# A change to a kernel

A Trainium2 kernel in raw Bass. Each change is traced through the code before it is run; then its result is given, and at the end why.

## The inputs

From the reference program:

~~~python
kernel_name = 'mk_decoder_postln_d1_seqx_r4_b80d73'
~~~

The reference program's inputs, by name, type and shape:

~~~text
x: float32 [2, 1024, 256]
ctx_1024: float32 [2, 64, 256]
mask_BxS2_ik0: int32 [2, 64]
L0_attn_qkv_w: float32 [768, 256]
L0_attn_qkv_b: float32 [768]
L0_attn_out_w: float32 [256, 256]
L0_attn_out_b: float32 [256]
L0_xattn_Wq: float32 [256, 256]
L0_xattn_Wk: float32 [256, 256]
L0_xattn_Wv: float32 [256, 256]
L0_xattn_Wo: float32 [256, 256]
L0_ffn_router_w: float32 [256, 16]
L0_ffn_router_b: float32 [16]
L0_ffn_w1: float32 [16, 256, 512]
L0_ffn_b1: float32 [16, 512]
L0_ffn_w2: float32 [16, 512, 256]
L0_ffn_b2: float32 [16, 256]
~~~

## The kernel

This version passes the check below. Parts that the changes do not touch are left out, as marked.

~~~python
from contextlib import ExitStack
import concourse.bass as bass
from concourse import mybir
from concourse.alu_op_type import AluOpType as ALU
F32 = mybir.dt.float32
F32R = mybir.dt.float32r
I32 = mybir.dt.int32
U32 = mybir.dt.uint32
ACT = mybir.ActivationFunctionType
AX = mybir.AxisListType
ds = bass.ds
P = 128
B, S, D = 2, 1024, 256
KD = D // P
NT = B * S // P
TPB = S // P
HEADS, DK, SK = 16, 16, 64
HPC = P // DK
PAIRS = HEADS // 2
VW = DK + 1
LG = PAIRS * 2 * VW
E, K, I = 16, 4, 512
KI = I // P
CAP = B * S
SLOT = 256
RW = D + 16
TOKENS = B * S
LEAST = (TOKENS * K) // SLOT
PAIRS_LEAST = LEAST // 2
PAIRS_MOST = (LEAST + E) // 2
NSTEP = 2 * PAIRS_MOST
SUM_BANKS = 5
EPS = 1e-5
NEG = -10000.0
HIDDEN = NEG * 4.0
POOL_SETUP = 23
TABLE_STEPS = 17
KEEP_OK, VO_OK, SETUP_DVE = 2, 13, 15
RAMP = 3
BIAS = 2
def done(t):
    return t + 1 + BIAS
def freed(t):
    return t + 1
def upto(t, ahead):
    return min(t + ahead, NT - 1) if isinstance(t, int) else t + ahead
def pipeline(eng, n, stages, ramp=None, ramp_steps=0):
    depth = max(skew for skew, _ in stages)
    first = depth + depth % 2 + 2
    pairs = (n - first) // 2
    def static(t):
        for skew, fn in ramp if t < ramp_steps else stages:
            if 0 <= t - skew < n:
                fn(t - skew, (t - skew) % 2, (t - skew) // 2)
    for t in range(first):
        static(t)
    if pairs > 0:
        with eng.Fori(first // 2, first // 2 + pairs) as i:
            for q in range(2):
                for skew, fn in stages:
                    par = (q - skew) % 2
                    half = (q - skew - par) // 2
                    fn(i * 2 + (q - skew), par, i + half)
    for t in range(first + 2 * max(pairs, 0), n + depth):
        static(t)
def pipeline_upto(eng, more, stages):
    depth = max(skew for skew, _ in stages)
    first = depth + depth % 2 + 2
    for t in range(first):
# ... lines 70 to 83 left out
def decoder_layer(nc, x, ctx, mask, qkv_w, qkv_b, out_w, out_b, wq, wk, wv, wo,
                  router_w, router_b, w1, b1, w2, b2, out):
    xg_dram = nc.dram_tensor("expert_rows", [E * CAP + SLOT, RW], F32, kind="Internal").ap()
    sum_dram = nc.dram_tensor("expert_sum", [TOKENS + SLOT, D], F32, kind="Internal").ap()
# ... lines 88 to 91 left out
    with ExitStack() as stack:
        names = []
        def sem(name):
            return stack.enter_context(nc.semaphore(name))
        def count(name):
            s = sem(name)
            names.append(s)
            return s
        def sb(name, shape, dt=F32, where=stack):
            return where.enter_context(nc.sbuf_tensor(name, shape, dt))
        ps = stack.enter_context(nc.psum_tensor("ps", [P, 8, 512], F32))
# ... lines 103 to 128 left out
        def sbe(name, shape, dt=F32):
            return sb(name, shape, dt, early)
        a_h, a_l = sbe("a_h", [P, KD, D], F32R), sbe("a_l", [P, KD, D], F32R)
        wvo_h, wvo_l = sbe("wvo_h", [P, KD, D], F32R), sbe("wvo_l", [P, KD, D], F32R)
# ... lines 133 to 158 left out
        sT_h, sT_l = sbe("sT_h", [P, 2, KD, 2, P], F32R), sbe("sT_l", [P, 2, KD, 2, P], F32R)
        q_h, q_l = sbe("q_h", [P, KD, 2, P], F32R), sbe("q_l", [P, KD, 2, P], F32R)
        prob = sbe("prob", [P, 2, S])
        pT_h, pT_l = sbe("pT_h", [P, TPB, P], F32R), sbe("pT_l", [P, TPB, P], F32R)
        cq = sbe("cq", [P, 2, KD, P])
        cpT = sbe("cpT", [P, PAIRS, P])
        nmax = sbe("nmax", [P, 2])
# ... lines 166 to 192 left out
        def sbs(name, shape, dt=F32):
            return sb(name, shape, dt, setup)
# ... lines 195 to 208 left out
        def sbl(name, shape, dt=F32):
            return sb(name, shape, dt, late)
# ... lines 211 to 251 left out
        vh = count("vh"); vl = count("vl"); xres = count("xres"); xTh = count("xTh"); xTl = count("xTl")
        q_ps = count("q_ps"); qh = count("qh"); ql = count("ql"); s_ps = count("s_ps")
        mx = count("mx"); mxs = count("mxs"); ex = count("ex"); tp = count("tp"); pth = count("pth"); ptl = count("ptl")
# ... lines 255 to 279 left out
        st_o = sem("st_o")
        def mm3(pe, o, ah, al, bh, bl, first, last):
            pe.matmul(o, ah, bh, start=first, stop=False)
            pe.matmul(o, ah, bl, start=False, stop=False)
            return pe.matmul(o, al, bh, start=False, stop=last)
# ... lines 285 to 287 left out
        def _(sp):
# ... lines 289 to 295 left out
            def load_x(t, p, k):
                sp.wait_ge(xT_ps, freed(t))
                sp.wait_ge(xres, freed(t))
                sp.dma_start(x_in[:, p], x_rows[ds(t * 2 * P, 2 * P), :].rearrange("(a p) d -> p a d", p=P)).then_inc(ld_x[p], 16)
            pipeline(sp, NT // 2, [(0, load_x)])
# ... lines 301 to 338 left out
        def _(pool):
# ... lines 340 to 378 left out
            def residual(t, p, k):
                if isinstance(t, int) and t == 0:
                    pool.wait_ge(c_dve, VO_OK)
                pool.wait_ge(ld_x[p], 16 * k + 16)
                pool.tensor_tensor(x_all[:, ds(t * 2, 2), :], x_in[:, p], vo[:].unsqueeze(1).broadcast_to([P, 2, D]), ALU.add).then_inc(xres, 1)
            pipeline(pool, NT // 2, [(0, residual)])
            pool.wait_ge(c_dve, SETUP_DVE)
            kv = 0
            def kv_step(ins, kv):
                ins.then_inc(kv_ok, 1)
                pool.wait_ge(kv_ok, kv + 1)
                return kv + 1
# ... lines 391 to 399 left out
            def root(t, p, k):
                pool.wait_ge(var, done(t))
                pool.tensor_tensor(rstd[:, p:p + 1], ve[:, p:p + 1], mhalf[:], ALU.pow).then_inc(rst, 1)
            def keep_x1(t, p, k):
                pool.wait_ge(x1, done(t))
                pool.tensor_copy(x_all[:, ds(t, 1), :], xs[:, ds(p, 1), :]).then_inc(x1k, 1)
            pipeline(pool, NT, [(0, root), (0, keep_x1)])
            def causal(t, p, k):
                if isinstance(t, int) and t < B:
                    pool.wait_ge(first_ok, t + 1)
                    pool.affine_select(prob[:, p].rearrange("p (h k) -> p h k", k=SK), prob[:, p].rearrange("p (h k) -> p h k", k=SK),
                                       [[0, HEADS], [-1, SK]], ALU.is_ge, HIDDEN, base=0, channel_multiplier=1).then_inc(causal_ok, 1)
            def root2(t, p, k):
                pool.wait_ge(cvar, done(t))
                pool.tensor_tensor(rstd[:, p:p + 1], ve[:, p:p + 1], mhalf[:], ALU.pow).then_inc(crst, 1)
            def dispatch(t, p, k):
                pool.wait_ge(lidx, done(t))
                pool.wait_ge(dest, done(t))
                pool.wait_ge(lw, done(t))
                pool.wait_ge(xdc, done(t))
                pool.sem_inc(passed, 1)
                for r in range(K):
                    pool.indirect_dma_start(
                        out=xg_dram, out_offset=bass.IndirectOffsetOnAxis(ap=idx[:, p, r:r + 1], axis=0),
                        in_=xd[:, p, r], in_offset=None).then_inc(sc_dma[p][r], 16)
            pool.wait_ge(ld_zero, 16 * (E * CAP // (4 * SLOT) + 2))
            pipeline(pool, NT, [(1, causal), (3, root2), (6, dispatch)])
            def split_w2(t, p, k):
                pool.wait_ge(w2h, done(t))
                pool.wait_ge(yps, freed(t))
                pool.tensor_tensor(w2_l[:, p], w2f[:, p], f(w2_h[:, p]), ALU.subtract).then_inc(w2l, 1)
            def results(t, p, k):
                pool.wait_ge(yok, done(t))
                pool.wait_ge(hmrow, done(t))
                if isinstance(t, int) and t == 0:
                    pool.wait_ge(ld_sum, 16 * (NT // 2))
                else:
                    for c in range(2):
                        pool.wait_ge(st_y[1 - p][c], 16 * k + 16 * p)
# ... lines 439 to 452 left out
        def _(pe):
            def turn(bank, w):
                for kc in range(KD):
                    for ko in range(KD):
                        mm = pe.transpose(ps[:, bank, kc * D + ko * P:kc * D + (ko + 1) * P],
                                          w[:, ko, kc * P:(kc + 1) * P], ident[:])
                mm.then_inc(c_pe, 1)
# ... lines 460 to 502 left out
            pe.wait_ge(c_pool, POOL_SETUP)
            def turn_x(t, p, k):
                pe.wait_ge(ld_x[p], 16 * k + 16)
                pe.wait_ge(sTl, freed(t))
                for kc in range(KD):
                    for a in range(2):
                        mm = pe.transpose(ps[:, p, (kc * 2 + a) * P:(kc * 2 + a + 1) * P], x_in[:, p, a, kc * P:(kc + 1) * P], ident[:])
                mm.then_inc(xT_ps, 1)
            def values(t, p, k):
                pe.wait_ge(sTl, done(t))
                pe.wait_ge(sTh, done(t))
                pe.wait_ge(vl, freed(t))
                for a in range(2):
                    for kc in range(KD):
                        mm = mm3(pe, ps[:, 2 + p, a * D:(a + 1) * D], sT_h[:, p, kc, a], sT_l[:, p, kc, a],
                                 wvo_h[:, kc], wvo_l[:, kc], kc == 0, kc == KD - 1)
                mm.then_inc(v_ps, 1)
            pipeline(pe, NT // 2, [(0, turn_x), (1, values)])
            pe.wait_ge(vl, done(NT // 2 - 1))
            pe.wait_ge(vh, done(NT // 2 - 1))
            pe.wait_ge(xTl, done(NT // 2 - 1))
            def query(t, p, k):
                if p:
                    return
                pe.wait_ge(ql, freed(k) + 1)
                for jc in range(KD):
                    for ic in range(KD):
                        mm = mm3(pe, ps[:, 6, jc * 2 * P:(jc + 1) * 2 * P],
                                 a_h[:, ic, jc * P:(jc + 1) * P], a_l[:, ic, jc * P:(jc + 1) * P],
                                 xT_h[:, ic, ds(t * P, 2 * P)], xT_l[:, ic, ds(t * P, 2 * P)], ic == 0, ic == KD - 1)
                mm.then_inc(q_ps, 1)
            def scores(t, p, k):
                pe.wait_ge(ql, done(k))
                pe.wait_ge(qh, done(k))
                pe.wait_ge(ex, freed(t))
                b = t // TPB
                for jc in range(KD):
                    for kh in range(2):
                        mm = mm3(pe, ps[:, 2 * p + kh, :], q_h[:, jc, p], q_l[:, jc, p],
                                 xT_h[:, jc, ds(b * S + kh * 512, 512)], xT_l[:, jc, ds(b * S + kh * 512, 512)],
                                 jc == 0, jc == KD - 1)
                mm.then_inc(s_ps, 1)
            def turn_p(t, p, k):
                pe.wait_ge(ex, done(t))
                pe.wait_ge(ptl, freed(t) + 1)
                for kt in range(TPB):
                    mm = pe.transpose(ps[:, 4 + kt // 4, (kt % 4) * P:(kt % 4 + 1) * P],
                                      prob[:, p, kt * P:(kt + 1) * P], ident[:])
                mm.then_inc(tp, 1)
            def attend(t, p, k):
                pe.wait_ge(ptl, done(t))
                pe.wait_ge(pth, done(t))
                pe.wait_ge(x1c, freed(t) + 1)
                b = t // TPB
                for kt in range(TPB):
                    mm = mm3(pe, ps[:, 7, 0:D], pT_h[:, kt], pT_l[:, kt],
                             v_h[:, ds(b * TPB + kt, 1), :].rearrange("p a d -> p (a d)"),
                             v_l[:, ds(b * TPB + kt, 1), :].rearrange("p a d -> p (a d)"), kt == 0, kt == TPB - 1)
                mm.then_inc(o_ps, 1)
            def turn_x1(t, p, k):
                pe.wait_ge(x1, done(t))
                for kc in range(KD):
                    mm = pe.transpose(ps[:, 7, D + kc * P:D + (kc + 1) * P], xs[:, p, kc * P:(kc + 1) * P], ident[:])
                mm.then_inc(t1, 1)
            def cquery(t, p, k):
                if not (isinstance(t, int) and t == 0):
                    cquery_of(t, p, k)
            def cquery_of(t, p, k):
                pe.wait_ge(cqc, freed(t) + 1)
                if not (isinstance(t, int) and t < 4):
                    pe.wait_ge(x2t, done(t - 4))
                for oc in range(KD):
                    for ic in range(KD):
                        mm = pe.matmul(ps[:, 4, oc * P:(oc + 1) * P], wqT[:, ic, oc * P:(oc + 1) * P],
                                       x1T[:, ic, ds(p * S + k * P, P)], start=ic == 0, stop=ic == KD - 1)
                mm.then_inc(cq_ps, 1)
            def cscores(t, p, k):
                if not (isinstance(t, int) and t == 0):
                    cscores_of(t, p, k)
            def cscores_of(t, p, k):
                pe.wait_ge(cqc, done(t))
                if isinstance(t, int) and 0 < t <= B:
                    pe.wait_ge(first_ok, t)
                else:
                    pe.wait_ge(csub, freed(t) + 1)
                for hc in range(KD):
                    pe.matmul(ps[:, hc], cq[:, p, hc], kb[:, p * KD + hc].rearrange("p h k -> p (h k)"), start=True, stop=False)
                    mm = pe.matmul(ps[:, hc], ones_r[0:1], hide_r[:, p].rearrange("p h k -> p (h k)"), start=False, stop=True)
                mm.then_inc(cs_ps, 1)
            def cturn_p(t, p, k):
                pe.wait_ge(cex, done(t))
                pe.wait_ge(cpc, freed(t) + 1)
                for g in range(PAIRS):
                    mm = pe.transpose(ps[:, 2 + g // 4, (g % 4) * P:(g % 4 + 1) * P],
                                      prob[:, p, g * P:(g + 1) * P], ident[:])
                mm.then_inc(ctp, 1)
            def cattend(t, p, k):
                pe.wait_ge(cpc, done(t))
                pe.wait_ge(co, freed(t) + 1)
                if not (isinstance(t, int) and t < 3):
                    pe.wait_ge(lgb, done(t - 3))
                for g in range(PAIRS):
                    mm = pe.matmul(ps[:, 5, g * 2 * VW:(g + 1) * 2 * VW], cpT[:, g], vb[:, p, g], start=True, stop=True)
                mm.then_inc(co_ps, 1)
            def turn_o(t, p, k):
                pe.wait_ge(co, done(t))
                pe.wait_ge(coc, freed(t) + 1)
                for kc in range(KD):
                    mm = pe.transpose(ps[:, 6, kc * P:(kc + 1) * P], octx[:, p, kc * P:(kc + 1) * P], ident[:])
                mm.then_inc(cot, 1)
            def project(t, p, k):
                pe.wait_ge(coc, done(t))
                pe.wait_ge(cres, freed(t) + 1)
                if not (isinstance(t, int) and t < 4):
                    pe.wait_ge(lcar, done(t - 4))
                for kc in range(KD):
                    mm = pe.matmul(ps[:, 7, 0:D], oT[:, kc], woT[:, kc], start=kc == 0, stop=kc == KD - 1)
                mm.then_inc(cy, 1)
            def turn_x2(t, p, k):
                pe.wait_ge(x2, done(t))
                pe.wait_ge(x2t, freed(t) + 1)
                pe.wait_ge(cqc, done(upto(t, 3)))
                for kc in range(KD):
                    mm = pe.transpose(ps[:, 4, D + kc * P:D + (kc + 1) * P], xs[:, p, kc * P:(kc + 1) * P], ident[:])
                mm.then_inc(t2, 1)
            def logits(t, p, k):
                pe.wait_ge(x2t, done(t))
                pe.wait_ge(lgb, freed(t) + 1)
                pe.wait_ge(co, done(upto(t, 1)))
                for kc in range(KD):
                    mm = pe.matmul(ps[:, 5, LG:LG + E], x2T[:, p, kc], rw[:, kc], start=kc == 0, stop=kc == KD - 1)
                mm.then_inc(lg_ps, 1)
            def positions(t, p, k):
                pe.wait_ge(lmk, done(t))
                pe.wait_ge(lcar, freed(t) + 1)
                pe.wait_ge(cres, done(upto(t, 2)))
                pe.matmul(ps[:, 7, D:D + E], tri_r[:], mk[:, p], start=True, stop=True)
                pe.matmul(ps[:, 7, D + E:D + 2 * E], ones_r[:], mk[:, p], start=True, stop=True).then_inc(pos_ps, 1)
            def last_turn_x1(t, p, k):
                if isinstance(t, int) and t == NT - 1:
                    pe.wait_ge(kv_ok, B * (KD + 4))
                    pe.wait_ge(mask_ok, 4 + B)
                    cquery_of(0, 0, 0)
                    cscores_of(0, 0, 0)
                turn_x1(t, p, k)
            pipeline(pe, NT, [(2, turn_p), (1, scores), (3, last_turn_x1), (0, query), (2, attend)])
            pe.wait_ge(x1c, done(NT - 1))
            pipeline(pe, NT, [(1, cscores), (3, turn_o), (4, turn_x2), (2, cturn_p), (6, positions), (3, project),
                              (0, cquery), (4, logits), (2, cattend)])
            pe.wait_ge(lcar, done(NT - 1))
            pe.wait_ge(csub, done(NT - 1))
            pe.wait_ge(cpc, done(NT - 1))
            pe.wait_ge(cqc, done(NT - 1))
            pe.wait_ge(lgb, done(NT - 1))
            pe.wait_ge(x2t, done(NT - 1))
            pe.wait_ge(ld_b2, 16)
            pe.wait_ge(lsh, done(NT - 1))
            for g in range(NT // 4):
                if g >= 2:
                    pe.wait_ge(sh_act, g - 1)
                for t in range(4 * g, 4 * g + 4):
# ... lines 664 to 677 left out
            def turn_g(t, p, k):
                pe.wait_ge(f_x[p], 16 * k + 16)
                pe.wait_ge(gtl, freed(t))
                for c in range(2):
                    for kc in range(KD):
                        mm = pe.transpose(ps[:, p, kc * SLOT + c * P:kc * SLOT + (c + 1) * P],
                                          xg[:, p, c, kc * P:(kc + 1) * P], ident[:])
                mm.then_inc(gt, 1)
            def up(t, p, k):
                pe.wait_ge(gtl, done(t))
                pe.wait_ge(gth, done(t))
                pe.wait_ge(w1l, done(t))
                pe.wait_ge(gel, freed(t))
                for j in range(KI):
                    for kc in range(KD):
                        mm = mm3(pe, ps[:, 2 + 2 * p + j // 2, (j % 2) * SLOT:(j % 2 + 1) * SLOT],
                                 w1_h[:, p, kc, j::KI], w1_l[:, p, kc, j::KI], gT_h[:, p, kc], gT_l[:, p, kc],
                                 kc == 0, kc == KD - 1)
                mm.then_inc(hps, 1)
            def down(t, p, k):
                pe.wait_ge(hl, done(t))
                pe.wait_ge(hh, done(t))
                pe.wait_ge(w2l, done(t))
                pe.wait_ge(yok, freed(t))
                for c in range(2):
                    for j in range(KI):
                        mm = mm3(pe, ps[:, 6 + p, c * D:(c + 1) * D], h_h[:, p, j, c * P:(c + 1) * P],
                                 h_l[:, p, j, c * P:(c + 1) * P], w2_h[:, p, j], w2_l[:, p, j], j == 0, j == KI - 1)
                mm.then_inc(yps, 1)
# ... lines 707 to 709 left out
        def _(act):
# ... lines 711 to 721 left out
            act.activation(a_h[:].rearrange("p k c -> p (k c)"), ps[:, 6], ACT.Copy).then_inc(c_act, 1)
            act.wait_ge(c_mm, 2)
            act.activation(wvo_h[:].rearrange("p k c -> p (k c)"), ps[:, 7], ACT.Copy).then_inc(c_act, 1)
            act.wait_ge(c_pe, 2)
            act.activation(wqT[:].rearrange("p k c -> p (k c)"), ps[:, 1], ACT.Copy).then_inc(c_act, 1)
            act.wait_ge(c_pe, 5)
            act.activation(woT[:].rearrange("p k c -> p (k c)"), ps[:, 4], ACT.Copy).then_inc(c_act, 1)
            def x_high(t, p, k):
                act.wait_ge(xT_ps, done(t))
                act.wait_ge(v_ps, freed(t))
                act.activation(sT_h[:, p].rearrange("p k a c -> p (k a c)"), ps[:, p], ACT.Copy).then_inc(sTh, 1)
                act.activation(xT_h[:, :, ds(t * 2 * P, 2 * P)], ps[:, p].rearrange("p (k c) -> p k c", k=KD), ACT.Copy).then_inc(xTh, 1)
            def v_high(t, p, k):
                act.wait_ge(v_ps, done(t))
                act.activation(v_h[:, ds(t * 2, 2), :].rearrange("p a d -> p (a d)"), ps[:, 2 + p], ACT.Copy).then_inc(vh, 1)
            pipeline(act, NT // 2, [(0, x_high), (1, v_high)])
            def q_high(t, p, k):
                if p:
                    return
                act.wait_ge(q_ps, done(k))
                act.wait_ge(s_ps, freed(t) + 1)
                for jc in range(KD):
                    ins = act.activation(q_h[:, jc].rearrange("p a c -> p (a c)"), ps[:, 6, jc * 2 * P:(jc + 1) * 2 * P], ACT.Identity,
                                         bias=u[:, jc:jc + 1])
                ins.then_inc(qh, 1)
            def p_high(t, p, k):
                act.wait_ge(tp, done(t))
                act.wait_ge(o_ps, freed(t) + 1)
                act.activation(pT_h[:].rearrange("p k c -> p (k c)"), ps[:, 4:6].rearrange("p b c -> p (b c)"),
                               ACT.Copy).then_inc(pth, 1)
            def exps(t, p, k):
                act.wait_ge(mxs, done(t))
                act.wait_ge(s_ps, done(t))
                act.wait_ge(tp, freed(t))
                act.wait_ge(ri, freed(t))
                act.activation(prob[:, p], ps[:, 2 * p:2 * p + 2].rearrange("p b c -> p (b c)"), ACT.Exp,
                               bias=nmaxs[:, p:p + 1], scale=1.0 / 16.0, accum_out=rsum[:, p:p + 1]).then_inc(ex, 1)
            def x1_turned(t, p, k):
                act.wait_ge(t1, done(t))
                act.activation(x1T[:, :, ds(t * P, P)], ps[:, 7, D:2 * D].rearrange("p (k c) -> p k c", c=P),
                               ACT.Copy).then_inc(x1c, 1)
            def q_out(t, p, k):
                if not (isinstance(t, int) and t == 0):
                    q_copy(t, p, k)
            def q_copy(t, p, k):
                act.wait_ge(cq_ps, done(t))
                act.wait_ge(cs_ps, freed(t))
                act.activation(cq[:, p].rearrange("p k c -> p (k c)"), ps[:, 4, 0:D], ACT.Copy).then_inc(cqc, 1)
            def last_x1_turned(t, p, k):
                if isinstance(t, int) and t == NT - 1:
                    q_copy(0, 0, 0)
                x1_turned(t, p, k)
            pipeline(act, NT, [(2, p_high), (3, last_x1_turned), (0, q_high), (1, exps)])
            def p_out(t, p, k):
                act.wait_ge(ctp, done(t))
                act.wait_ge(co_ps, freed(t) + 1)
                act.activation(cpT[:].rearrange("p k c -> p (k c)"), ps[:, 2:4].rearrange("p b c -> p (b c)"),
                               ACT.Copy).then_inc(cpc, 1)
            def o_out(t, p, k):
                act.wait_ge(cot, done(t))
                act.wait_ge(cy, freed(t) + 1)
                act.activation(oT[:].rearrange("p k c -> p (k c)"), ps[:, 6, 0:D], ACT.Copy).then_inc(coc, 1)
            def cexps(t, p, k):
                act.wait_ge(csub, done(t))
                act.activation(prob[:, p], prob[:, p], ACT.Exp, scale=0.25).then_inc(cex, 1)
            def x2_turned(t, p, k):
                act.wait_ge(t2, done(t))
                act.wait_ge(lg_ps, freed(t))
                act.activation(x2T[:, p].rearrange("p k c -> p (k c)"), ps[:, 4, D:2 * D], ACT.Copy).then_inc(x2t, 1)
            def keep_x2(t, p, k):
                act.wait_ge(x2, done(t))
                act.activation(x_all[:, ds(p * TPB + k, 1), :], xs[:, ds(p, 1), :], ACT.Copy).then_inc(x2k, 1)
            def pack(t, p, k):
                act.wait_ge(x2k, done(t))
                if not (isinstance(t, int) and t < 2):
                    for r in range(K):
                        act.wait_ge(sc_dma[p][r], 16 * k)
                act.sem_inc(passed, 1)
                act.activation(xd[:, p, :, 0:D], x_all[:, ds(p * TPB + k, 1), :].broadcast_to([P, K, D]), ACT.Copy).then_inc(xdc, 1)
            def rexps(t, p, k):
                act.wait_ge(lmx, done(t))
                act.activation(lexp[:, p], lg[:, p], ACT.Exp, bias=lmax[:, p:p + 1], accum_out=lsum[:, p:p + 1]).then_inc(lex, 1)
            pipeline(act, NT, [(3, o_out), (4, x2_turned), (2, p_out), (1, cexps), (0, q_out), (5, pack), (4, keep_x2), (4, rexps)],
                     ramp=[(3, o_out), (4, x2_turned), (2, p_out), (0, q_out), (1, cexps), (5, pack), (4, keep_x2), (4, rexps)], ramp_steps=RAMP)
            for g in range(NT // 4):
                act.wait_ge(sh_pe, g + 1)
# ... lines 808 to 811 left out
            def y_out(t, p, k):
                act.wait_ge(yps, done(t))
                act.wait_ge(hmon, done(t))
                if not (isinstance(t, int) and t < 2):
                    for c in range(2):
                        act.wait_ge(st_y[p][c], 16 * k)
                act.sem_inc(passed, 1)
                for c in range(2):
                    ins = act.activation(yb[:, p, c], ps[:, 6 + p, c * D:(c + 1) * D], ACT.Copy, scale=home_on[:, p, c, 1:2])
                ins.then_inc(yok, 1)
            def g_high(t, p, k):
                act.wait_ge(gt, done(t))
                act.wait_ge(hps, freed(t))
                act.activation(gT_h[:, p].rearrange("p k c -> p (k c)"), ps[:, p], ACT.Copy).then_inc(gth, 1)
            def gelus(t, p, k):
                act.wait_ge(hps, done(t))
                act.wait_ge(f_b1[p], 16 * k + 16)
                act.wait_ge(hl, freed(t))
                act.wait_ge(hh, freed(t))
                for j in range(KI):
                    ins = act.activation(hf[:, p, j], ps[:, 2 + 2 * p + j // 2, (j % 2) * SLOT:(j % 2 + 1) * SLOT],
                                         ACT.Gelu, bias=b1f[:, p, j:j + 1])
                ins.then_inc(gel, 1)
            def h_high(t, p, k):
                act.wait_ge(gel, done(t))
                act.wait_ge(yps, freed(t))
                act.activation(h_h[:, p], hf[:, p], ACT.Copy).then_inc(hh, 1)
# ... lines 839 to 847 left out
        def _(dve):
            n = [0]
            def step(ins):
                n[0] += 1
                ins.then_inc(c_dve, 1)
            def low(o, src, hi):
                step(dve.tensor_tensor(o, src, f(hi), ALU.subtract))
# ... lines 855 to 880 left out
            dve.wait_ge(c_mm, 5)
            step(dve.tensor_copy(v_sb[:].rearrange("p b d -> p (b d)"), ps[:, 2]))
            assert n[0] == SETUP_DVE, n[0]
            dve.wait_ge(c_pool, POOL_SETUP)
            def x_low(t, p, k):
                dve.wait_ge(xTh, done(t))
                dve.wait_ge(v_ps, freed(t))
                dve.tensor_tensor(sT_l[:, p].rearrange("p k a c -> p (k a c)"), ps[:, p], f(sT_h[:, p].rearrange("p k a c -> p (k a c)")),
                                  ALU.subtract).then_inc(sTl, 1)
                dve.wait_ge(sTl, done(t))
                dve.tensor_copy(xT_l[:, :, ds(t * 2 * P, 2 * P)], f(sT_l[:, p].rearrange("p k a c -> p k (a c)"))).then_inc(xTl, 1)
            def v_low(t, p, k):
                dve.wait_ge(vh, done(t))
                dve.tensor_tensor(v_l[:, ds(t * 2, 2), :].rearrange("p a d -> p (a d)"), ps[:, 2 + p],
                                  f(v_h[:, ds(t * 2, 2), :].rearrange("p a d -> p (a d)")), ALU.subtract).then_inc(vl, 1)
            pipeline(dve, NT // 2, [(0, x_low), (1, v_low)])
            def norm(t, p, src, dst, s_in, s_bn, s_ag, s_var, s_rst, s_out):
                dve.wait_ge(s_in, done(t))
                dve.bn_stats(bn[:, p], src).then_inc(s_bn, 1)
                dve.wait_ge(s_bn, done(t))
                dve.sem_inc(passed, 1)
                dve.bn_aggr(mv[:, p], bn[:, p]).then_inc(s_ag, 1)
                dve.wait_ge(s_ag, done(t))
                dve.tensor_scalar(ve[:, p:p + 1], mv[:, p, 1:2], EPS, None, ALU.add).then_inc(s_var, 1)
                dve.wait_ge(s_rst, done(t))
                dve.tensor_scalar(dst, src, mv[:, p, 0:1], rstd[:, p:p + 1], ALU.subtract, ALU.mult).then_inc(s_out, 1)
            dve.wait_ge(xres, done(NT // 2 - 1))
            def row_max(t, p, k):
                dve.wait_ge(s_ps, done(t))
                dve.wait_ge(ex, freed(t))
                dve.tensor_reduce(nmax[:, p:p + 1], ps[:, 2 * p:2 * p + 2].rearrange("p b c -> p (b c)"), AX.X, ALU.max).then_inc(mx, 1)
                dve.wait_ge(mx, done(t))
                dve.tensor_scalar(nmaxs[:, p:p + 1], nmax[:, p:p + 1], -1.0 / 16.0, None, ALU.mult).then_inc(mxs, 1)
            def q_low(t, p, k):
                if p:
                    return
                dve.wait_ge(qh, done(k))
                dve.wait_ge(s_ps, freed(t) + 1)
                for jc in range(KD):
                    ins = dve.scalar_tensor_tensor(q_l[:, jc].rearrange("p a c -> p (a c)"), ps[:, 6, jc * 2 * P:(jc + 1) * 2 * P], u[:, jc:jc + 1],
                                                   f(q_h[:, jc].rearrange("p a c -> p (a c)")), ALU.add, ALU.subtract)
                ins.then_inc(ql, 1)
            def p_low(t, p, k):
                dve.wait_ge(pth, done(t))
                dve.wait_ge(o_ps, freed(t) + 1)
                dve.tensor_tensor(pT_l[:].rearrange(flat), ps[:, 4:6].rearrange("p b c -> p (b c)"), f(pT_h[:].rearrange(flat)),
                                  ALU.subtract).then_inc(ptl, 1)
            def finish(t, p, k):
                dve.wait_ge(ex, done(t))
                dve.reciprocal(rinv[:, p:p + 1], rsum[:, p:p + 1]).then_inc(ri, 1)
                dve.wait_ge(ri, done(t))
                dve.wait_ge(o_ps, done(t))
                dve.scalar_tensor_tensor(yres[:, p], ps[:, 7, 0:D], rinv[:, p:p + 1],
                                         x_all[:, ds(t, 1), :].rearrange("p a d -> p (a d)"), ALU.mult, ALU.add).then_inc(res, 1)
                dve.wait_ge(t1, freed(t))
                dve.wait_ge(x1k, freed(t))
                norm(t, p, yres[:, p], xs[:, p], res, bns, bna, var, rst, x1)
            pipeline(dve, NT, [(3, finish), (2, p_low), (1, row_max), (0, q_low)])
            heads = "p (h k) -> p h k"
            def scored(t, p):
                if isinstance(t, int) and t < B:
                    return prob[:, p].rearrange(heads, k=SK)
                return ps[:, 0:2].rearrange("p b (h k) -> p (b h) k", k=SK)
            def head_max(t, p, k):
                dve.wait_ge(cs_ps, done(t))
                if isinstance(t, int) and t < B:
                    dve.tensor_copy(prob[:, p], ps[:, 0:2].rearrange("p b c -> p (b c)")).then_inc(first_ok, 1)
                    dve.wait_ge(causal_ok, t + 1)
                dve.tensor_reduce(hmax[:, p], scored(t, p), AX.X, ALU.max).then_inc(cmx, 1)
            def sub_max(t, p, k):
                dve.wait_ge(cmx, done(t))
                dve.wait_ge(ctp, freed(t))
                dve.tensor_tensor(prob[:, p].rearrange(heads, k=SK), scored(t, p),
                                  hmax[:, p].unsqueeze(2).broadcast_to([P, HEADS, SK]), ALU.subtract).then_inc(csub, 1)
            pv = ps[:, 5, 0:PAIRS * 2 * VW].rearrange("p (h c) -> p h c", c=VW)
            def head_inv(t, p, k):
                dve.wait_ge(co_ps, done(t))
                dve.reciprocal(hinv[:, p].unsqueeze(2), pv[:, :, DK:VW]).then_inc(cinv, 1)
            def head_norm(t, p, k):
                dve.wait_ge(cinv, done(t))
                dve.wait_ge(cot, freed(t))
                dve.tensor_tensor(octx[:, p].rearrange("p (h d) -> p h d", d=DK), pv[:, :, 0:DK],
                                  hinv[:, p].unsqueeze(2).broadcast_to([P, HEADS, DK]), ALU.mult).then_inc(co, 1)
            def residual2(t, p, k):
                dve.wait_ge(cy, done(t))
                dve.tensor_tensor(yres[:, p], ps[:, 7, 0:D],
                                  x_all[:, ds(p * TPB + k, 1), :].rearrange("p a d -> p (a d)"), ALU.add).then_inc(cres, 1)
            def stats2(t, p, k):
                dve.wait_ge(cres, done(t))
                dve.bn_stats(bn[:, p], yres[:, p]).then_inc(cbns, 1)
            def aggr2(t, p, k):
                dve.wait_ge(cbns, done(t))
                dve.sem_inc(passed, 1)
                dve.bn_aggr(mv[:, p], bn[:, p]).then_inc(cbna, 1)
            def var2(t, p, k):
                dve.wait_ge(cbna, done(t))
                dve.tensor_scalar(ve[:, p:p + 1], mv[:, p, 1:2], EPS, None, ALU.add).then_inc(cvar, 1)
            def norm2(t, p, k):
                dve.wait_ge(crst, done(t))
                dve.wait_ge(t2, freed(t))
                dve.wait_ge(x2k, freed(t))
                dve.tensor_scalar(xs[:, p], yres[:, p], mv[:, p, 0:1], rstd[:, p:p + 1], ALU.subtract, ALU.mult).then_inc(x2, 1)
            def logits_out(t, p, k):
                dve.wait_ge(lg_ps, done(t))
                dve.wait_ge(co_ps, done(upto(t, 2)))
                dve.tensor_tensor(lg[:, p], ps[:, 5, LG:LG + E], rb[:], ALU.add).then_inc(lgb, 1)
            def logits_max(t, p, k):
                dve.wait_ge(lgb, done(t))
                dve.tensor_reduce(lmax[:, p:p + 1], lg[:, p], AX.X, ALU.max, negate=True).then_inc(lmx, 1)
            def router_inv(t, p, k):
                dve.wait_ge(lex, done(t))
                dve.reciprocal(linv[:, p:p + 1], lsum[:, p:p + 1]).then_inc(lin, 1)
            def router_probs(t, p, k):
                dve.wait_ge(lin, done(t))
                dve.tensor_scalar(rp[:, p], lexp[:, p], linv[:, p:p + 1], None, ALU.mult).then_inc(lpr, 1)
            def largest(t, p, k):
                dve.wait_ge(lpr, done(t))
                dve.sem_inc(passed, 1)
                dve.max(mx8[:, p], rp[:, p]).then_inc(l8, 1)
            def chosen(t, p, k):
                dve.wait_ge(l8, done(t))
                dve.sem_inc(passed, 1)
                dve.max_index(ix8[:, p], mx8[:, p], rp[:, p]).then_inc(li8, 1)
                dve.tensor_reduce(wsum[:, p:p + 1], mx8[:, p, 0:K], AX.X, ALU.add).then_inc(lws, 1)
            def chosen_float(t, p, k):
                dve.wait_ge(li8, done(t))
                dve.tensor_copy(ixf[:, p], ix8[:, p, 0:K]).then_inc(lif, 1)
                dve.wait_ge(lws, done(t))
                dve.reciprocal(winv[:, p:p + 1], wsum[:, p:p + 1]).then_inc(lwi, 1)
            def one_hot(t, p, k):
                dve.wait_ge(lif, done(t))
                dve.tensor_tensor(oh[:, p], iota16[:].unsqueeze(1).broadcast_to([P, K, E]),
                                  ixf[:, p].unsqueeze(2).broadcast_to([P, K, E]), ALU.is_equal).then_inc(loh, 1)
            def chosen_mask(t, p, k):
                dve.wait_ge(loh, done(t))
                dve.wait_ge(pos_ps, freed(t))
                with nc.allow_low_precision(reason="a sum of zeros and at most a one is exact"):
                    dve.tensor_reduce(mk[:, p], oh[:, p].rearrange("p r e -> p e r"), AX.X, ALU.add).then_inc(lmk, 1)
            def all_shares(t, p, k):
                dve.wait_ge(lmk, done(t))
                dve.scalar_tensor_tensor(shares[:, ds(p * TPB + k, 1), :].rearrange("p a e -> p (a e)"), rp[:, p], winv[:, p:p + 1],
                                         f(mk[:, p]), ALU.mult, ALU.mult).then_inc(lsh, 1)
            def rows_of(t, p, k):
                dve.wait_ge(pos_ps, done(t))
                dve.wait_ge(cy, done(upto(t, 3)))
                dve.wait_ge(lcar, freed(t) + 1)
                dve.tensor_tensor(pos[:, p], ps[:, 7, D:D + E], carry[:], ALU.add).then_inc(lpos, 1)
            def next_rows(t, p, k):
                dve.wait_ge(pos_ps, done(t))
                dve.tensor_tensor(carry[:], ps[:, 7, D + E:D + 2 * E], carry[:], ALU.add).then_inc(lcar, 1)
            def pick_rows(t, p, k):
                dve.wait_ge(lpos, done(t))
                dve.tensor_tensor(ohp[:, p], oh[:, p], pos[:, p].unsqueeze(1).broadcast_to([P, K, E]), ALU.mult).then_inc(lohp, 1)
            def slots(t, p, k):
                dve.wait_ge(lohp, done(t))
                dve.tensor_reduce(slotf[:, p], ohp[:, p], AX.X, ALU.add).then_inc(lsl, 1)
            def indices(t, p, k):
                dve.wait_ge(lsl, done(t))
                for r in range(K):
                    if not (isinstance(t, int) and t < 2):
                        dve.wait_ge(sc_dma[p][r], 16 * k)
                dve.tensor_copy(idx[:, p], slotf[:, p]).then_inc(lidx, 1)
                dve.tensor_scalar(xd[:, p, :, D], xd[:, p, :, D], float(P), None, ALU.add).then_inc(dest, 1)
                dve.wait_ge(lwi, done(t))
                dve.tensor_scalar(xd[:, p, :, D + 1], mx8[:, p, 0:K], winv[:, p:p + 1], None, ALU.mult).then_inc(lw, 1)
# ... lines 1046 to 1050 left out
            def tstep(ins):
                m[0] += 1
                ins.then_inc(tb_dve, 1)
                dve.wait_ge(tb_dve, m[0])
            NB = CAP // SLOT
# ... lines 1056 to 1083 left out
            def split_w1(t, p, k):
                dve.wait_ge(f_w1[p], 16 * k + 16)
                dve.wait_ge(hps, freed(t))
                dve.tensor_copy(w1_h[:, p], w1f[:, p]).then_inc(w1h, 1)
                dve.wait_ge(w1h, done(t))
                dve.tensor_tensor(w1_l[:, p], w1f[:, p], f(w1_h[:, p]), ALU.subtract).then_inc(w1l, 1)
            def w2_high(t, p, k):
                dve.wait_ge(f_w2[p], 16 * k + 16)
                dve.wait_ge(yps, freed(t))
                dve.tensor_copy(w2_h[:, p], w2f[:, p]).then_inc(w2h, 1)
            def home_in(t, p, k):
                dve.wait_ge(f_x[p], 16 * k + 16)
                dve.wait_ge(hmon, freed(t))
                dve.tensor_copy(home[:, p], xg[:, p, :, D:D + 2]).then_inc(hm, 1)
            def home_further(t, p, k):
                dve.wait_ge(hm, done(t))
                dve.wait_ge(hmrow, freed(t))
                dve.wait_ge(yok, freed(t))
                dve.tensor_copy(home_on[:, p], home[:, p]).then_inc(hmon, 1)
            def g_low(t, p, k):
                dve.wait_ge(gth, done(t))
                dve.wait_ge(hps, freed(t))
                dve.tensor_tensor(gT_l[:, p].rearrange(flat), ps[:, p], f(gT_h[:, p].rearrange(flat)), ALU.subtract).then_inc(gtl, 1)
            def h_low(t, p, k):
                dve.wait_ge(hh, done(t))
                dve.wait_ge(yps, freed(t))
                dve.tensor_tensor(h_l[:, p], hf[:, p], f(h_h[:, p]), ALU.subtract).then_inc(hl, 1)
            def home_rows(t, p, k):
                dve.wait_ge(hmon, done(t))
                if not (isinstance(t, int) and t < 2):
                    for c in range(2):
                        dve.wait_ge(st_y[p][c], 16 * k)
                dve.tensor_copy(home_row[:, p], home_on[:, p, :, 0]).then_inc(hmrow, 1)
# ... lines 1117 to 1119 left out
            def shifts(m):
                dve.wait_ge(erst, m + 1)
                if m >= 2:
                    dve.wait_ge(eo, 2 * m - 2)
                dve.scalar_tensor_tensor(shift[:, m % 2], tmv[:, m % 2, :, 0], -1.0, trstd[:, m % 2], ALU.mult, ALU.mult).then_inc(shift_ok, 1)
# ... lines 1125 to 1140 left out
_INS = ['x', 'ctx_1024', 'mask_BxS2_ik0', 'L0_attn_qkv_w', 'L0_attn_qkv_b', 'L0_attn_out_w', 'L0_attn_out_b',
        'L0_xattn_Wq', 'L0_xattn_Wk', 'L0_xattn_Wv', 'L0_xattn_Wo', 'L0_ffn_router_w', 'L0_ffn_router_b',
        'L0_ffn_w1', 'L0_ffn_b1', 'L0_ffn_w2', 'L0_ffn_b2']
def kernel(**inputs):
# ... lines 1145 to 1149 left out
    for name in _INS:
        a = np.ascontiguousarray(inputs[name])
        arrays[f"in_{name}"] = a
        args.append(nc.dram_tensor(f"in_{name}", a.shape, mybir.dt.from_np(a.dtype), kind="ExternalInput").ap())
    args.append(nc.dram_tensor("out", (B, S, D), F32, kind="ExternalOutput").ap())
# ... lines 1155 to 1158 left out
~~~

## The check

Each version is built for the chip and then run in the instruction-level simulator with its race detector on. The run must end, and the outputs must be finite and agree with the reference within bounds. A version can fail by a data race, a semaphore race, a deadlock, NaN or inf, wrong values, a read of memory that it has not written, or a refusal by the build. The simulator fills memory that was never written with NaN and refuses most reads of bytes that still belong to an earlier tile.

## Change 1, to the kernel above

~~~diff
--- before.py
+++ after.py
@@ -44,6 +44,8 @@
     return t + 1
 def upto(t, ahead):
     return min(t + ahead, NT - 1) if isinstance(t, int) else t + ahead
+def score_bank(t, p):
+    return 4 if isinstance(t, int) and t == 0 else 2 * p
 def pipeline(eng, n, stages, ramp=None, ramp_steps=0):
     depth = max(skew for skew, _ in stages)
     first = depth + depth % 2 + 2
@@ -517,13 +519,10 @@
                         mm = mm3(pe, ps[:, 2 + p, a * D:(a + 1) * D], sT_h[:, p, kc, a], sT_l[:, p, kc, a],
                                  wvo_h[:, kc], wvo_l[:, kc], kc == 0, kc == KD - 1)
                 mm.then_inc(v_ps, 1)
-            pipeline(pe, NT // 2, [(0, turn_x), (1, values)])
-            pe.wait_ge(vl, done(NT // 2 - 1))
-            pe.wait_ge(vh, done(NT // 2 - 1))
-            pe.wait_ge(xTl, done(NT // 2 - 1))
             def query(t, p, k):
-                if p:
-                    return
+                if not p and not (isinstance(t, int) and t == 0):
+                    query_of(t, p, k)
+            def query_of(t, p, k):
                 pe.wait_ge(ql, freed(k) + 1)
                 for jc in range(KD):
                     for ic in range(KD):
@@ -532,16 +531,33 @@
                                  xT_h[:, ic, ds(t * P, 2 * P)], xT_l[:, ic, ds(t * P, 2 * P)], ic == 0, ic == KD - 1)
                 mm.then_inc(q_ps, 1)
             def scores(t, p, k):
+                if not (isinstance(t, int) and t == 0):
+                    scores_of(t, p, k)
+            def scores_of(t, p, k):
                 pe.wait_ge(ql, done(k))
                 pe.wait_ge(qh, done(k))
                 pe.wait_ge(ex, freed(t))
                 b = t // TPB
                 for jc in range(KD):
                     for kh in range(2):
-                        mm = mm3(pe, ps[:, 2 * p + kh, :], q_h[:, jc, p], q_l[:, jc, p],
+                        mm = mm3(pe, ps[:, score_bank(t, p) + kh, :], q_h[:, jc, p], q_l[:, jc, p],
                                  xT_h[:, jc, ds(b * S + kh * 512, 512)], xT_l[:, jc, ds(b * S + kh * 512, 512)],
                                  jc == 0, jc == KD - 1)
                 mm.then_inc(s_ps, 1)
+            def values_and_first(t, p, k):
+                if isinstance(t, int) and t == NT // 2 - 3:
+                    pe.wait_ge(xTh, done(0))
+                    pe.wait_ge(xTl, done(0))
+                    query_of(0, 0, 0)
+                if isinstance(t, int) and t == NT // 2 - 2:
+                    pe.wait_ge(xTh, done(TPB // 2 - 1))
+                    pe.wait_ge(xTl, done(TPB // 2 - 1))
+                    scores_of(0, 0, 0)
+                values(t, p, k)
+            pipeline(pe, NT // 2, [(0, turn_x), (1, values_and_first)])
+            pe.wait_ge(vl, done(NT // 2 - 1))
+            pe.wait_ge(vh, done(NT // 2 - 1))
+            pe.wait_ge(xTl, done(NT // 2 - 1))
             def turn_p(t, p, k):
                 pe.wait_ge(ex, done(t))
                 pe.wait_ge(ptl, freed(t) + 1)
@@ -645,7 +661,8 @@
                     cquery_of(0, 0, 0)
                     cscores_of(0, 0, 0)
                 turn_x1(t, p, k)
-            pipeline(pe, NT, [(2, turn_p), (1, scores), (3, last_turn_x1), (0, query), (2, attend)])
+            pipeline(pe, NT, [(2, turn_p), (1, scores), (3, last_turn_x1), (0, query), (2, attend)],
+                     ramp=[(1, scores), (2, turn_p), (3, last_turn_x1), (0, query), (2, attend)], ramp_steps=3)
             pe.wait_ge(x1c, done(NT - 1))
             pipeline(pe, NT, [(1, cscores), (3, turn_o), (4, turn_x2), (2, cturn_p), (6, positions), (3, project),
                               (0, cquery), (4, logits), (2, cattend)])
@@ -734,16 +751,21 @@
             def v_high(t, p, k):
                 act.wait_ge(v_ps, done(t))
                 act.activation(v_h[:, ds(t * 2, 2), :].rearrange("p a d -> p (a d)"), ps[:, 2 + p], ACT.Copy).then_inc(vh, 1)
-            pipeline(act, NT // 2, [(0, x_high), (1, v_high)])
             def q_high(t, p, k):
-                if p:
-                    return
+                if not p and not (isinstance(t, int) and t == 0):
+                    q_high_of(t, p, k)
+            def q_high_of(t, p, k):
                 act.wait_ge(q_ps, done(k))
                 act.wait_ge(s_ps, freed(t) + 1)
                 for jc in range(KD):
                     ins = act.activation(q_h[:, jc].rearrange("p a c -> p (a c)"), ps[:, 6, jc * 2 * P:(jc + 1) * 2 * P], ACT.Identity,
                                          bias=u[:, jc:jc + 1])
                 ins.then_inc(qh, 1)
+            def v_high_and_first(t, p, k):
+                if isinstance(t, int) and t == NT // 2 - 3:
+                    q_high_of(0, 0, 0)
+                v_high(t, p, k)
+            pipeline(act, NT // 2, [(0, x_high), (1, v_high_and_first)])
             def p_high(t, p, k):
                 act.wait_ge(tp, done(t))
                 act.wait_ge(o_ps, freed(t) + 1)
@@ -754,7 +776,7 @@
                 act.wait_ge(s_ps, done(t))
                 act.wait_ge(tp, freed(t))
                 act.wait_ge(ri, freed(t))
-                act.activation(prob[:, p], ps[:, 2 * p:2 * p + 2].rearrange("p b c -> p (b c)"), ACT.Exp,
+                act.activation(prob[:, p], ps[:, score_bank(t, p):score_bank(t, p) + 2].rearrange("p b c -> p (b c)"), ACT.Exp,
                                bias=nmaxs[:, p:p + 1], scale=1.0 / 16.0, accum_out=rsum[:, p:p + 1]).then_inc(ex, 1)
             def x1_turned(t, p, k):
                 act.wait_ge(t1, done(t))
@@ -893,7 +915,6 @@
                 dve.wait_ge(vh, done(t))
                 dve.tensor_tensor(v_l[:, ds(t * 2, 2), :].rearrange("p a d -> p (a d)"), ps[:, 2 + p],
                                   f(v_h[:, ds(t * 2, 2), :].rearrange("p a d -> p (a d)")), ALU.subtract).then_inc(vl, 1)
-            pipeline(dve, NT // 2, [(0, x_low), (1, v_low)])
             def norm(t, p, src, dst, s_in, s_bn, s_ag, s_var, s_rst, s_out):
                 dve.wait_ge(s_in, done(t))
                 dve.bn_stats(bn[:, p], src).then_inc(s_bn, 1)
@@ -904,22 +925,33 @@
                 dve.tensor_scalar(ve[:, p:p + 1], mv[:, p, 1:2], EPS, None, ALU.add).then_inc(s_var, 1)
                 dve.wait_ge(s_rst, done(t))
                 dve.tensor_scalar(dst, src, mv[:, p, 0:1], rstd[:, p:p + 1], ALU.subtract, ALU.mult).then_inc(s_out, 1)
-            dve.wait_ge(xres, done(NT // 2 - 1))
             def row_max(t, p, k):
+                if not (isinstance(t, int) and t == 0):
+                    row_max_of(t, p, k)
+            def row_max_of(t, p, k):
                 dve.wait_ge(s_ps, done(t))
                 dve.wait_ge(ex, freed(t))
-                dve.tensor_reduce(nmax[:, p:p + 1], ps[:, 2 * p:2 * p + 2].rearrange("p b c -> p (b c)"), AX.X, ALU.max).then_inc(mx, 1)
+                dve.tensor_reduce(nmax[:, p:p + 1], ps[:, score_bank(t, p):score_bank(t, p) + 2].rearrange("p b c -> p (b c)"), AX.X, ALU.max).then_inc(mx, 1)
                 dve.wait_ge(mx, done(t))
                 dve.tensor_scalar(nmaxs[:, p:p + 1], nmax[:, p:p + 1], -1.0 / 16.0, None, ALU.mult).then_inc(mxs, 1)
             def q_low(t, p, k):
-                if p:
-                    return
+                if not p and not (isinstance(t, int) and t == 0):
+                    q_low_of(t, p, k)
+            def q_low_of(t, p, k):
                 dve.wait_ge(qh, done(k))
                 dve.wait_ge(s_ps, freed(t) + 1)
                 for jc in range(KD):
                     ins = dve.scalar_tensor_tensor(q_l[:, jc].rearrange("p a c -> p (a c)"), ps[:, 6, jc * 2 * P:(jc + 1) * 2 * P], u[:, jc:jc + 1],
                                                    f(q_h[:, jc].rearrange("p a c -> p (a c)")), ALU.add, ALU.subtract)
                 ins.then_inc(ql, 1)
+            def v_low_and_first(t, p, k):
+                if isinstance(t, int) and t == NT // 2 - 3:
+                    q_low_of(0, 0, 0)
+                if isinstance(t, int) and t == NT // 2 - 1:
+                    row_max_of(0, 0, 0)
+                v_low(t, p, k)
+            pipeline(dve, NT // 2, [(0, x_low), (1, v_low_and_first)])
+            dve.wait_ge(xres, done(NT // 2 - 1))
             def p_low(t, p, k):
                 dve.wait_ge(pth, done(t))
                 dve.wait_ge(o_ps, freed(t) + 1)
~~~

### Trace

1. Hunks, in order.
- `score_bank(t, p)`: new helper; bank 4 for a static t of 0, otherwise `2 * p`.
- PE query: split into `query`, which skips static t 0, and `query_of`; touches PSUM bank 6, `ql`, `q_ps`. The value pipeline and the three waits on `vl`, `vh`, `xTl` move lower.
- PE scores: split into `scores`/`scores_of`, with score_bank (banks 4 and 5 for t 0); touches `s_ps`, `ex`, `qh`, `ql`.
- `values_and_first`: emits `query_of(0, 0, 0)` at t 5 and `scores_of(0, 0, 0)` at t 6, with waits on `xTh`, `xTl`.
- PE attention pipeline: a ramp of 3 steps with scores ahead of turn_p.
- ACT: `q_high`/`q_high_of`, with `v_high_and_first` emitting at t 5; `exps` reads score_bank.
- DVE: `row_max`/`row_max_of`, `q_low`/`q_low_of`; `v_low_and_first` emits `q_low_of` at t 5 and `row_max_of` at t 7. The wait on `xres` moves after the pipeline.

2. Constants. NT = 2·1024/128 = 16, NT // 2 = 8, TPB = 8. BIAS = 2, `done(t)` = t + 3, `freed(t)` = t + 1. In the passing code `pe.wait_ge(sTl, freed(t))` at t 0 and 1 asks for 1 and 2, and `freed(t) + 1` at t 0 asks for 2 before any stage has raised it. The counted semaphores therefore begin at 2, and the n-th increment reaches n + 2.

3. How `pipeline(eng, 8, [(0, a), (1, b)])` unrolls: depth = 1, `first = depth + depth % 2 + 2` = 4, `pairs = (n - first) // 2` = 2. The head is `for t in range(first): static(t)`, t = 0..3, giving a(0..3) and b(0..2) with Python ints. The middle is `with eng.Fori(first // 2, first // 2 + pairs) as i`, i from 2 to 3, with `fn(i * 2 + (q - skew), par, i + half)`. Its trips run a(4), b(3), a(5), b(4), then a(6), b(5), a(7), b(6). The tail is `range(first + 2 * max(pairs, 0), n + depth)` = range(8, 9), which gives b(7) alone as a Python int.

4. Does `values_and_first` ever see t 5 or t 6 as an int? Its tests read `isinstance(t, int) and t == NT // 2 - 3` and `t == NT // 2 - 2`, with values 5 and 6. By step 3, b(5) and b(6) belong to the Fori body, traced once per q with an expression in the loop variable. `upto` carries the same distinction: `min(...) if isinstance(t, int) else t + ahead`. The int calls of b are 0, 1, 2 and 7 only. Neither condition is true on any traced call, so `query_of(0, 0, 0)` and `scores_of(0, 0, 0)` are never emitted on PE.

5. The same test on the other engines. ACT's `v_high_and_first` uses `NT // 2 - 3` = 5: never an int, so `q_high_of(0, 0, 0)` is not emitted. DVE's `q_low_of(0, 0, 0)` has the same test and is also missing. DVE's other test is `t == NT // 2 - 1`, which is 7. That is the tail call, and it is an int: `row_max_of(0, 0, 0)` is emitted, immediately before `v_low(7)`.

6. Do the later pipelines restore iteration 0? `query` has `if not p and not (isinstance(t, int) and t == 0)`; `scores`, `q_high`, `q_low` and `row_max` carry the same exclusion. In the 16-step pipeline t 0 is in the static head (depth 3, first 6), so it is an int and is skipped. Iteration 0 of query, scores, q_high and q_low exists nowhere in the program.

7. Following DVE through the tail. x_low(0..7) and v_low(0..6) have run with no new waits. At the tail step, `row_max_of(0, 0, 0)` comes first with `dve.wait_ge(s_ps, done(0))`, which asks for 3. `s_ps` starts at 2, and its only printed increment is `mm.then_inc(s_ps, 1)` in `scores_of`. DVE remains at this wait until PE completes one score. `v_low(7)` lies behind it in DVE's own instruction stream.

8. Following PE. After its value pipeline, PE reaches `pe.wait_ge(vl, done(NT // 2 - 1))`, asking for 10. `vl` gets one increment per v_low; after v_low(0..6) it stands at 2 + 7 = 9. The tenth value needs v_low(7). Every call of `scores` that PE still emits belongs to `pipeline(pe, NT, ...)`, which is after this wait. PE waits for DVE's v_low(7), and DVE waits for a PE score: a cycle with no third supplier.

9. Can PE get as far as that wait, or does it stop earlier? values(7) asks `sTl` and `sTh` for 10, both supplied by x_low(7) and x_high(7) in the last Fori trip, and `vl` for `freed(7)` = 8, met after v_low(5). PE therefore passes values(7), and `v_ps` reaches 10. ACT's v_high(7) then brings `vh` to 10. Only `vl` is short.

10. Could something else raise `s_ps` or `vl`? ACT's later `q_high(2)` waits on `q_ps`, which PE has not raised; `exps(0)` asks `mxs` for 3, which is raised after row_max_of's reduce. Pool's `root` waits on `var`, which DVE's finish raises. None of them raises the two semaphores in the cycle.

11. Is there an earlier data race? The moved `xres` wait protects the `x_all` read in `finish`, which still comes after it, so nothing opens there. Banks 4 and 5 for score 0 are never written, since scores_of(0) is not emitted; the row_max_of reduce on those banks is never reached because its wait does not end. PE's value pipeline otherwise has the instructions it had before, so the first eight value steps keep their order.

12. Remaining places. The PE ramp moves scores ahead of turn_p for three steps; that code is behind the blocked wait. `score_bank` yields slices 4:6 or 2p:2p+2, each inside the 8 banks, so no bounds question arises. `scores_of` is called with an expression t in the loop, where score_bank returns `2 * p` with p a Python int, so the address is legal.

13. Weighing. The deadlock in steps 7 and 8 does not depend on timing: DVE stands before v_low(7) asking `s_ps` for 3, PE stands before all scores asking `vl` for 10 with 9 available. The lost iteration 0 would also leave `q_ps` and `s_ps` one short later, but that code is not reached. The omitted lines hold no part of either chain beyond the counts' start at 2. The expected first failure is a hang.

Verdict before the run: it deadlocks (chance of passing: 3 in 100).

### Result

The version deadlocked.

~~~text
DeadlockException: Deadlock detected!
simulate(): machine quiescent with 9 timeline(s) still parked — deadlock:
  Core 0: DVE waits for PE, PE waits for DVE.
  The program has branches, so an instruction said to be still to come may never run.
  Core 0: DVE is stuck at I-3995 (EventSemaphore, just before kernel.py:934): s_ps (Sem131) is 2 and must be >= 3. PE I-1271 (Matmult, kernel.py:286) would add 1, but comes 14 instructions after I-1257, where PE is stuck; 6 more instructions would add to it.
  Core 0: PE is stuck at I-1257 (EventSemaphore, just before kernel.py:284): vl (Sem124) is 9 and must be >= 10. DVE I-4000 (TensorTensor, kernel.py:916) would add 1, but comes 3 instructions after I-3995, where DVE is stuck.
  Core 0: SP is stuck at I-214 (EventSemaphore, just after kernel.py:309): tb (Sem204) is 0 and must be >= 1. DVE I-5017 (TensorCopy, kernel.py:1109) would add 1, but comes 556 instructions after I-3995, where DVE is stuck.
  Core 0: ACT is stuck at I-3179 (EventSemaphore, just before kernel.py:779): mxs (Sem133) is 2 and must be >= 3. DVE I-3998 (TensorScalarPtr, kernel.py:936) would add 1, but comes 2 instructions after I-3995, where DVE is stuck; 7 more instructions would add to it.
  Core 0: PL is stuck at I-600 (TensorTensor, kernel.py:404): var (Sem143) is 2 and must be >= 3. DVE I-4027 (TensorScalarPtr, kernel.py:925) would add 1, but comes 19 instruct
~~~

## Trying a fix

Steps 4, 5, 7 and 8 found it: I-3995 waits for `s_ps` 3 because `scores_of(0, 0, 0)` was never emitted, and I-1257 waits for `vl` 10. Indices 5 and 6 must be Python integers on all three engines; keeping those pipelines unrolled preserves the intended positions.

~~~diff
--- before.py
+++ after.py
@@ -47,8 +47,8 @@
 def score_bank(t, p):
     return 4 if isinstance(t, int) and t == 0 else 2 * p
-def pipeline(eng, n, stages, ramp=None, ramp_steps=0):
+def pipeline(eng, n, stages, ramp=None, ramp_steps=0, tail=0):
     depth = max(skew for skew, _ in stages)
     first = depth + depth % 2 + 2
-    pairs = (n - first) // 2
+    pairs = (n - first - tail) // 2
     def static(t):
         for skew, fn in ramp if t < ramp_steps else stages:
@@ -555,5 +555,5 @@
                     scores_of(0, 0, 0)
                 values(t, p, k)
-            pipeline(pe, NT // 2, [(0, turn_x), (1, values_and_first)])
+            pipeline(pe, NT // 2, [(0, turn_x), (1, values_and_first)], tail=4)
             pe.wait_ge(vl, done(NT // 2 - 1))
             pe.wait_ge(vh, done(NT // 2 - 1))
@@ -766,5 +766,5 @@
                     q_high_of(0, 0, 0)
                 v_high(t, p, k)
-            pipeline(act, NT // 2, [(0, x_high), (1, v_high_and_first)])
+            pipeline(act, NT // 2, [(0, x_high), (1, v_high_and_first)], tail=4)
             def p_high(t, p, k):
                 act.wait_ge(tp, done(t))
@@ -951,5 +951,5 @@
                     row_max_of(0, 0, 0)
                 v_low(t, p, k)
-            pipeline(dve, NT // 2, [(0, x_low), (1, v_low_and_first)])
+            pipeline(dve, NT // 2, [(0, x_low), (1, v_low_and_first)], tail=4)
             dve.wait_ge(xres, done(NT // 2 - 1))
             def p_low(t, p, k):
~~~

With `pairs` 0, steps 4 to 8 are static, so indices 5, 6 and 7 emit query, scores and maximum before `v_low(7)`. The first score uses free banks 4 and 5, and `turn_p(0)` waits for `ex` before reusing them. The risk is newly reached code: early reads of `u`, `a_h` and bank 6 likely follow setup, whose lines are partly omitted. The counts in both attention ramps agree, so passing is likely. Chance of passing: 85 in 100.

The patched version passed the check.

The run confirms the cure as a whole; no chip ran it. The three value pipelines lose their loop; `tail=2` would already unroll steps 6 to 8 (not run). "Indices 5 and 6 must be Python integers" holds only for hooks left there: index 7 already was one, and index 6 carries a hook on PE alone. Of the two printed ramps the change adds only PE's; ACT's belongs to the cross-attention pipeline and is unchanged, and the try shows no counts for either. The remarks on `u`, `a_h` and bank 6 guess at left-out lines.

## Why change 1 failed

The rule, from the code: `isinstance(t, int)` is decided when the program is built, so a hook on a step whose t is an expression in the loop variable is never emitted. Before the change iteration 0 stood in the static head of the 16-step pipeline, and no score wait stood before `v_low(7)`. A chip would hang too: the Trainium skill's page "Debugging Trainium Hangs" names unsatisfiable semaphore waits as a cause.

The trace in hindsight. The forecast was right. Step 4 decided it; steps 7 and 8 then gave the exact waits that the message prints. The seven score increments left in the code, for scores 1 to 4 in the static head, two in the loop body and one in the tail, agree with the message's one plus six more. Step 10's `mxs` and `var` waits match where ACT and Pool are parked. Step 1 lists the hooks as emitting at t 5 and t 6, which is what the edit intends and not what is emitted; steps 4 and 5 correct it. Step 1 also says that the wait on `xres` moves after the pipeline, but DVE issued it after the value pipeline before the change too, so its place in the stream is the same. The failing run leaves the ramp and the use of banks 4 and 5 untested; the patched version reaches both and passes. It also restores iteration 0, whose loss step 6 finds.

To carry over. When work is hooked to a step number of a pipeline that unrolls only its head and tail, list which steps arrive as Python ints for each stage's skew before trusting `isinstance(t, int) and t == ...`. Then check that a wait emitted on one engine has its producer emitted on the other, ahead of anything that waits back.
